# Recommendation tower with gathered embeddings, layer norms, feature interactions and an MLP

A Trainium2 kernel in raw Bass, and a series of changes to it. Each change is traced through the code, then its result is given.

The kernel takes 2048 samples in 16 tiles of 128, and `over_tiles` gives every engine but the sync engine a body for t = 0 to 17 whose flags `load`, `inter` and `top` keep three tiles at different stages. GPSIMD issues 26 indirect gathers a tile into `rows[0]` or `rows[1]`, by parity. The tensor engine transposes these rows and multiplies them by `gram`; VectorE and ScalarE turn the result into `row_r`, and `scale_rows` writes `scaled`, which `mix` reads. Later stages project and normalise the mixed rows, form pairwise interactions in `bank_z`, and run a linear layer and three dense layers. All ordering between engines comes from semaphores that the code increments and awaits by hand, with counts that grow over the tiles.

## The inputs

The reference program's inputs, by name, type and shape:

~~~text
r_dense_t: float32 [2048, 256]
ids: int32 [2048, 26]
tbl_0: float32 [1250, 64]
tbl_1: float32 [1000, 64]
tbl_2: float32 [12500, 64]
tbl_3: float32 [1250, 64]
tbl_4: float32 [125000, 64]
tbl_5: float32 [125000, 64]
tbl_6: float32 [125000, 64]
tbl_7: float32 [1000, 64]
tbl_8: float32 [12500, 64]
tbl_9: float32 [1000, 64]
tbl_10: float32 [1250, 64]
tbl_11: float32 [1250, 64]
tbl_12: float32 [12500, 64]
tbl_13: float32 [12500, 64]
tbl_14: float32 [1250, 64]
tbl_15: float32 [12500, 64]
tbl_16: float32 [12500, 64]
tbl_17: float32 [1250, 64]
tbl_18: float32 [1250, 64]
tbl_19: float32 [1250, 64]
tbl_20: float32 [1250, 64]
tbl_21: float32 [1250, 64]
tbl_22: float32 [1250, 64]
tbl_23: float32 [1250, 64]
tbl_24: float32 [1000, 64]
tbl_25: float32 [12500, 64]
W_top1: float32 [768, 512]
b_top1: float32 [512]
W_top2: float32 [512, 256]
b_top2: float32 [256]
W_top3: float32 [256, 1]
L0_rec_Wd: float32 [128, 256]
L0_rec_gd: float32 [128]
L0_rec_bd: float32 [128]
L0_rec_Ws: float32 [128, 64]
L0_rec_gs: float32 [128]
L0_rec_bs: float32 [128]
L0_rec_Wsi: float32 [32, 26]
L0_rec_gsi: float32 [32]
L0_rec_bsi: float32 [32]
L0_rec_Wl: float32 [512, 528]
L0_rec_gl: float32 [512]
L0_rec_bl: float32 [512]
~~~

## The kernel

This version passes the check below. Parts that the changes do not touch are left out, as marked.

~~~python
from contextlib import ExitStack
import numpy as np
import concourse.bass as bass
from concourse import mybir
F32 = mybir.dt.float32
F32R = mybir.dt.float32r
I32 = mybir.dt.int32
ALU = mybir.AluOpType
ACT = mybir.ActivationFunctionType
AX_X = mybir.AxisListType.X
P = 128
B = 2048
N_SP, D = 26, 64
D_DENSE = 256
E = 128
PROJ = 32
MAXD, USED = 512, 384
H1, H2 = 512, 256
EPS = 1e-5
TILE = 128
TILES = B // TILE
BLK = TILE // 2
CHUNKS = BLK * N_SP // P
GROUPS = [range(c, min(c + 4, CHUNKS)) for c in range(0, CHUNKS, 4)]
BANK = 512
SPB = BANK // PROJ
MIX_BANKS = BLK // SPB
QUAD = 4
OTHERS = QUAD + 1
ZCOLS = OTHERS + QUAD * PROJ
QUADS = TILE // QUAD
QPK = PROJ // 4
STEPS = QPK + 1
Y_PART = [0, 1, 2, 0]
ZBANKS = 4
ZBATCH = [3, 3, 2]
ZDVE = [1, 2, 1]
ZDVE_TILE = sum(n > 0 for n in ZDVE)
COLS = [("gd", 1), ("bd", 1), ("gsi_p", 1), ("bsi_p", 1), ("gsi_q", STEPS), ("bsi_q", STEPS), ("gl", 3), ("bl", 3),
        ("b1", 4), ("b2", 2)]
def chunk_windows():
    out, at = [], 0
    for c in range(CHUNKS):
        first, last = c * P // N_SP, (c * P + P - 1) // N_SP
        while first <= last:
            bank = first // SPB
# ... lines 47 to 51 left out
            first = end
    return out, at
def last_batch(j):
    return min(b for b in range(3) if sum(ZBATCH[:b + 1]) * ZBANKS * QUAD >= (j + 1) * 2 * SPB)
WINDOWS, WIN_COLS = chunk_windows()
def tower(nc, io):
    with ExitStack() as ctx:
        def sb(name, shape, dt=F32):
            return ctx.enter_context(nc.sbuf_tensor(name, shape, dt))
        def sem(name):
            return ctx.enter_context(nc.semaphore(name))
        bank_a, bank_b, bank_c, bank_d = (
            ctx.enter_context(nc.psum_tensor(f"bank_{n}", [P, BANK], F32)) for n in "abcd")
        bank_z = ctx.enter_context(nc.psum_tensor("bank_z", [P, ZBANKS, BANK], F32))
        ident = sb("ident", [P, P])
        ones = sb("ones", [P, P])
        eps = sb("eps", [P, 1])
        ids_all = sb("ids_all", [P, TILES * 2 * CHUNKS], I32)
        row_base = sb("row_base", [P, 2 * CHUNKS], I32)
        ws_t = sb("ws_t", [P, E])
        gs_row = sb("gs_row", [P, E])
# ... lines 73 to 98 left out
        sum_x = sb("sum_x", [P, B])
        ids = [sb(f"ids{i}", [P, 2 * CHUNKS], I32) for i in range(2)]
        rows = [sb(f"rows{i}", [P, CHUNKS, 2 * D]) for i in range(2)]
        rows_t = sb("rows_t", [P, CHUNKS, P])
        scaled = sb("scaled", [P, CHUNKS, 2 * D])
        row_var = sb("row_var", [P, 2 * CHUNKS])
        row_std = sb("row_std", [P, 2 * CHUNKS])
        row_r = sb("row_r", [P, 2 * CHUNKS])
        mixed = sb("mixed", [P, 2, 2, BANK], F32R)
        y = sb("y", [P, 3, 2, BANK])
        y_sq = sb("y_sq", [P, 2, 2, BANK])
        y_var = sb("y_var", [P, MIX_BANKS, 2 * SPB])
        y_std = sb("y_std", [P, MIX_BANKS, 2 * SPB])
        y_r = sb("y_r", [P, MIX_BANKS, 2 * SPB])
        r_vec = sb("r_vec", [P, QUADS, ZCOLS])
        zd = sb("zd", [P, STEPS, TILE])
        l_sq = sb("l_sq", [P, MAXD])
        l_var = sb("l_var", [P, 1])
        l_std = sb("l_std", [P, 1])
        l_r = sb("l_r", [P, 1])
        z_row = sb("z_row", [P, USED])
        z_t = sb("z_t", [P, 3, TILE])
        h1 = sb("h1", [P, 4, TILE])
        h2 = sb("h2", [P, 2, TILE])
        x_row = [sb(f"x_row{i}", [P, 4, E]) for i in range(2)]
        x_var = sb("x_var", [P, TILES])
        x_std = sb("x_std", [P, TILES])
        x_r = sb("x_r", [P, TILES])
        out_row = sb("out_row", [1, B])
        s_ids, s_small, s_wsi, s_wl, s_dense, s_top = (
            sem(n) for n in ("ids_loaded", "small_loaded", "wsi_loaded", "wl_loaded", "dense_loaded", "top_loaded"))
        gathered = [[sem(f"gathered_{parity}_{g}") for g in range(len(GROUPS))] for parity in ("even", "odd")]
        ids_ready = sem("ids_ready")
        ids_seen = sem("ids_seen")
        prep = sem("prep")
        pe_prep = sem("pe_prep")
        act_prep = sem("act_prep")
        fold_done = sem("fold_done")
        wl_scaled = sem("wl_scaled")
        wl_centred = sem("wl_centred")
        bl_done = sem("bl_done")
        sum_x_done = sem("sum_x_done")
        sum_x_kept = sem("sum_x_kept")
        x_squared = sem("x_squared")
        turned = sem("turned")
        turned_kept = sem("turned_kept")
        gram_done = sem("gram_done")
        quad_done = sem("quad_done")
        var_done = sem("var_done")
        rstd_done = sem("rstd_done")
        rows_scaled = sem("rows_scaled")
        row_std_done = sem("row_std_done")
        mix_done = sem("mix_done")
# ... lines 152 to 180 left out
        def z_moves(batch):
# ... lines 182 to 185 left out
            for j in range(QUAD):
                src = bank_z[PROJ * j:PROJ * (j + 1), :, 0:per_bank * ZCOLS]
                src = src.rearrange("p n (g c) -> p n g c", c=ZCOLS)
                def to(k, t0, t1, j=j):
                    v = zd[PROJ * k:PROJ * (k + 1), t0:t1, first:first + n]
                    return v.rearrange("p t (n g j) -> p n g j t", n=ZBANKS, j=QUAD)[:, :, :, j, :]
                for k in range(4):
                    c = OTHERS + PROJ * j + QPK * k
# ... lines 194 to 196 left out
            cut = 6 * (QUAD - ZDVE[batch])
            return out[:cut], out[cut:]
        prep_at = {}
        block = ctx.enter_context(nc.Block())
        def over_tiles(eng, body):
            body(0, 0, True, True, False, False)
            body(1, 1, True, True, True, False)
            body(2, 0, True, True, True, True)
            body(3, 1, True, True, True, True)
            with eng.Fori(2, TILES // 2 - 1) as i:
                body(i * 2, 0, True, True, True, True)
                body(i * 2 + 1, 1, True, True, True, True)
            body(TILES - 2, 0, True, True, True, True)
            body(TILES - 1, 1, False, True, True, True)
            body(TILES, 0, False, False, True, True)
            body(TILES + 1, 1, False, False, False, True)
        @block.vector
        def _(dve):
            count = [0]
            def step(ins, name=None):
                count[0] += 1
                ins.then_inc(prep, 1)
                if name:
                    assert name not in prep_at
                    prep_at[name] = count[0]
                dve.wait_ge(prep, count[0])
# ... lines 223 to 225 left out
            dve.wait_ge(s_small, 16 * 7)
            step(v.tensor_reduce(means[:, 0:1], ws_t[:], AX_X, ALU.add))
            step(v.tensor_scalar(means[:, 0:1], means[:, 0:1], -1.0 / E, None, ALU.mult))
            step(v.tensor_scalar(ws_t[:], ws_t[:], means[:, 0:1], None, ALU.add), "ws_centred")
            step(v.memset(gram[:], 0.0))
            step(v.tensor_tensor(gs_row[:], ws_t[:], gs_row[:], ALU.mult))
            step(v.tensor_copy(proj_hi[:], gs_row[:]))
            step(v.tensor_tensor(proj_lo[:], gs_row[:], proj_hi[:].bitcast(F32), ALU.subtract))
            dve.wait_ge(pe_prep, 1)
            step(v.tensor_copy(ws_e[:], bank_a[:, 0:P]), "ws_e")
            step(v.tensor_reduce(means[0:N_SP, 0:1], wsi_n[:], AX_X, ALU.add))
            step(v.tensor_scalar(means[0:N_SP, 0:1], means[0:N_SP, 0:1], -1.0 / PROJ, None, ALU.mult))
            step(v.tensor_scalar(wsi_n[:], wsi_n[:], means[0:N_SP, 0:1], None, ALU.add), "wsi_n")
# ... lines 239 to 259 left out
            def scale_x(j):
                four = slice(4 * j, 4 * j + 4)
                dve.wait_ge(act_prep, j + 1)
                step(v.reciprocal(x_r[:, four], x_std[:, four]))
                if j >= 2:
                    dve.wait_ge(pe_prep, 8 + j - 2)
                step(v.tensor_tensor(x_row[j % 2][:], bank_z[:, j, :].rearrange("b (t e) -> b t e", t=4),
                                     x_r[:, four].rearrange("b (t o) -> b t o", o=1).broadcast_to([P, 4, E]),
                                     ALU.mult), f"x_row{j}")
            def finish_x(j):
                dve.wait_ge(pe_prep, 8 + j)
                step(v.tensor_scalar(x_t[:, j * BANK:(j + 1) * BANK], bank_m[j % 2][:], col["gd"], col["bd"],
                                     ALU.mult, ALU.add), "end" if j == 3 else f"x{j}")
            scale_x(0)
            for j in range(3):
# ... lines 275 to 278 left out
            fw = fold_w[:, :, 0:64]
            step(v.tensor_tensor(fw, mask_a[:].rearrange("p (o n) -> p o n", o=1).broadcast_to([P, STEPS, 64]),
                                 bq.broadcast_to([P, STEPS, 64]), ALU.mult))
            step(v.scalar_tensor_tensor(out=fw, in0=mask_b[:], scalar=col["bsi_p"], in1=fw, op0=ALU.mult, op1=ALU.add))
            step(v.tensor_scalar(fold_w[:, :, 64:65], bq, col["bsi_p"], float(E), ALU.mult, ALU.mult))
            step(v.tensor_scalar(col["gsi_q"], col["gsi_q"], col["gsi_p"], None, ALU.mult), "fold_w")
            finish_x(3)
            def last_step_weights():
                dve.wait_ge(fold_done, 1)
                last = wl[:, QPK, :]
                step(v.tensor_scalar(last, last, col["gsi_q"][:, QPK:STEPS], None, ALU.mult))
                step(v.tensor_scalar(wl[3 * PROJ:P, QPK, :], bank_l[0:PROJ, :], col["gsi_p"][0:PROJ, :], None, ALU.mult))
                step(v.tensor_copy(wl[32:33, QPK, :], bank_l[32:33, :]))
                step(v.tensor_copy(wl[64:65, QPK, :], bank_l[64:65, :]))
                step(v.tensor_reduce(means[:, QPK:STEPS], last, AX_X, ALU.add))
            def top_weights():
                dve.wait_ge(bl_done, 1)
                step(v.tensor_tensor(b1[:], bank_w[:, 0:4], col["b1"], ALU.add))
                for c in range(3):
                    step(v.tensor_scalar(w1[:, c, :], w1[:, c, :], col["gl"][:, c:c + 1], None, ALU.mult),
                         "w1" if c == 2 else None)
            def linear_means():
                dve.wait_ge(wl_scaled, QPK)
                step(v.tensor_scalar(means[:, 0:STEPS], means[:, 0:STEPS], -1.0 / MAXD, None, ALU.mult), "wl_means")
            def tile_work(t, par, more, load, inter, top):
                def keep_z(batch):
                    if not ZDVE[batch]:
                        return
                    dve.wait_ge(z_done, 3 * (t - 1) + batch + 1)
                    if batch == 0 and top:
                        dve.wait_ge(l_done, t - 1)
                    for to, src in z_moves(batch)[1]:
                        ins = v.tensor_copy(to, src)
                    ins.then_inc(z_kept_dve, 1)
                def keep_low(j):
                    for blk in range(2):
                        own, other = slice(D * blk, D * (blk + 1)), slice(D * (1 - blk), D * (2 - blk))
                        dve.wait_ge(mix_hi, 8 * t + 2 * j + blk + 1)
                        if inter or j >= 2:
                            dve.wait_ge(y_done, 8 * t + 2 * j + blk - 3)
                        v.tensor_tensor(mixed[other, j % 2, blk, :], bank_m[j % 2][own, :],
                                        mixed[own, j % 2, blk, :].bitcast(F32), ALU.subtract).then_inc(mix_lo, 1)
                def keep_y(j):
                    for blk in range(2):
                        dve.wait_ge(y_done, 8 * t + 2 * j + blk + 1)
                        if j == 3:
                            dve.wait_ge(y_squared, 8 * t + blk + 1)
                            dve.wait_ge(r_ready, 4 * t + 1)
                        elif inter:
                            dve.wait_ge(y_squared, 8 * t)
                            dve.wait_ge(r_ready, 4 * t)
                        v.tensor_tensor(
                            y[:, Y_PART[j], blk, :].rearrange("e (s p) -> e s p", p=PROJ),
                            bank_g[blk][:].rearrange("e (s p) -> e s p", p=PROJ),
                            y_bias[:].rearrange("e (o p) -> e o p", o=1).broadcast_to([P, SPB, PROJ]),
                            ALU.add).then_inc(y_kept, 1)
                def y_mean_square(j):
                    dve.wait_ge(y_squared, 8 * t + 2 * j + 2)
                    if inter:
                        dve.wait_ge(y_std_done, 4 * (t - 1) + j + 1)
                    v.tensor_reduce(y_var[:, j, :], y_sq[:, j % 2, :, :].rearrange("e a (s p) -> e (a s) p", p=PROJ),
                                    AX_X, ALU.add).then_inc(y_var_done, 1)
                def y_scale(t, j, inter):
                    dve.wait_ge(y_std_done, 4 * t + j + 1)
                    if inter:
                        dve.wait_ge(r_ready, 4 * (t - 1) + j + 1)
                    v.reciprocal(y_r[:, j, :], y_std[:, j, :]).then_inc(y_r_done, 1)
                    dve.wait_ge(y_r_done, 4 * t + j + 1)
                    if inter:
                        dve.wait_ge(z_done, 3 * (t - 1) + last_batch(j) + 1)
                    for blk in range(2):
                        quad = (2 * j + blk) * (SPB // QUAD)
                        ins = v.tensor_tensor(
                            r_vec[:, quad:quad + SPB // QUAD, OTHERS:ZCOLS].rearrange("e g (s p) -> e g s p", p=PROJ),
                            y[:, Y_PART[j], blk, :].rearrange("e (g s p) -> e g s p", g=SPB // QUAD, p=PROJ),
                            y_r[:, j, blk * SPB:(blk + 1) * SPB].rearrange("e (g s o) -> e g s o", s=QUAD, o=1)
                            .broadcast_to([P, SPB // QUAD, QUAD, PROJ]), ALU.mult)
                    ins.then_inc(r_ready, 1)
                def square_form(g):
                    dve.wait_ge(gram_done, 4 * t + g + 1)
                    if inter:
                        dve.wait_ge(mix_done, 4 * t)
                    a, b = GROUPS[g][0], GROUPS[g][-1] + 1
                    v.tensor_tensor(scaled[:, a:b, :],
                                    bank_g[g % 2][:, 0:(b - a) * P].rearrange("p (c n) -> p c n", n=P),
                                    rows[par][:, a:b, :], ALU.mult).then_inc(quad_done, 1)
                def row_mean_square():
                    dve.wait_ge(quad_done, 4 * (t + 1))
                    if inter:
                        dve.wait_ge(row_std_done, t)
                    v.tensor_reduce(row_var[:], scaled[:].rearrange("p c (a d) -> p (c a) d", d=D), AX_X, ALU.add)\
                        .then_inc(var_done, 1)
                def row_reciprocal():
                    dve.wait_ge(row_std_done, t + 1)
                    if inter:
                        dve.wait_ge(rows_scaled, 4 * t)
                    v.reciprocal(row_r[:], row_std[:]).then_inc(rstd_done, 1)
                def scale_rows(groups):
                    dve.wait_ge(rstd_done, t + 1)
                    dve.wait_ge(var_done, t + 1)
                    for g in groups:
                        a, b = GROUPS[g][0], GROUPS[g][-1] + 1
                        v.tensor_tensor(scaled[:, a:b, :].rearrange("p c (a d) -> p (c a) d", d=D),
                                        rows[par][:, a:b, :].rearrange("p c (a d) -> p (c a) d", d=D),
                                        row_r[:, 2 * a:2 * b].rearrange("p (n o) -> p n o", o=1)
                                        .broadcast_to([P, 2 * (b - a), D]), ALU.mult).then_inc(rows_scaled, 1)
                def linear_reciprocal():
                    dve.wait_ge(l_std_done, t)
                    if top:
                        dve.wait_ge(z_scaled, t - 1)
                    v.reciprocal(l_r[:], l_std[:]).then_inc(l_r_done, 1)
                if load:
                    square_form(0)
                    square_form(1)
                    square_form(2)
                    square_form(3)
                    row_mean_square()
                    row_reciprocal()
                    scale_rows([0])
                if inter:
                    keep_z(0)
                if load:
                    scale_rows([1])
                    scale_rows([2])
                    keep_low(0)
                if inter:
                    y_scale(t - 1, 3, top)
                if load:
                    scale_rows([3])
                    keep_y(0)
                if inter:
                    keep_z(1)
                if load:
                    y_mean_square(0)
                    keep_low(1)
                if inter:
                    keep_z(2)
                if load and not inter:
                    last_step_weights()
                if load:
                    keep_y(1)
                    keep_low(2)
                    keep_low(3)
                    keep_y(2)
                    y_mean_square(1)
                    y_scale(t, 0, inter)
                    y_mean_square(2)
                    keep_y(3)
                    y_scale(t, 1, inter)
                    y_mean_square(3)
                if inter:
                    linear_reciprocal()
                if load:
                    y_scale(t, 2, inter)
                if inter and not top:
                    top_weights()
                if load and not inter:
                    linear_means()
            over_tiles(dve, tile_work)
        @block.sync
        def _(sp):
            for dst, src in ((ids_all, "ids"), (row_base, "row_base")):
                sp.dma_start(dst[:], io[src]).then_inc(s_ids, 16)
            for dst, src in ((ws_t, "ws_t"), (gs_row, "gs_row"), (ident, "ident"), (cols, "cols"),
                             (wd_t, "wd_t"), (wsi_n, "wsi_n"), (bs_row, "bs_row")):
                sp.dma_start(dst[:], io[src]).then_inc(s_small, 16)
            sp.dma_start(dense_t[:], io["dense_t"]).then_inc(s_dense, 16)
            sp.dma_start(wsi_b[:], io["wsi_b"]).then_inc(s_wsi, 16)
            for dst, src in ((wl, "wl"), (mask_a, "mask_a"), (mask_b, "mask_b")):
                sp.dma_start(dst[:], io[src]).then_inc(s_wl, 16)
            for dst, src in ((w1, "w1"), (w2, "w2"), (w3, "w3")):
                sp.dma_start(dst[:], io[src]).then_inc(s_top, 16)
            sp.wait_ge(out_kept, TILES)
            sp.dma_start(io["out"].rearrange("b o -> o b"), out_row[:]).then_inc(stored, 16)
            sp.wait_ge(stored, 16)
        @block.gpsimd
        def _(pool):
            pool.wait_ge(s_ids, 32)
            def gather(t, par, more, load, inter, top):
                if not load:
                    return
                if top:
                    pool.wait_ge(rows_scaled, len(GROUPS) * (t - 1))
                if top:
                    for g in range(len(GROUPS)):
                        pool.wait_ge(gathered[par][g], (t - par) * (16 * len(GROUPS[g])))
                nc.gpsimd.tensor_tensor(ids[par][:], ids_all[:, bass.ds(t * (2 * CHUNKS), 2 * CHUNKS)],
                                        row_base[:], ALU.add).then_inc(ids_ready, 1)
                pool.wait_ge(ids_ready, t + 1)
                pool.sem_inc(ids_seen, 1)
                for n in range(2 * CHUNKS):
                    c, blk = divmod(n, 2)
                    nc.gpsimd.indirect_dma_start(
                        rows[par][:, c, D * blk:D * (blk + 1)], None, io["table"],
                        bass.IndirectOffsetOnAxis(ap=ids[par][:, n:n + 1], axis=0)).then_inc(gathered[par][c // len(GROUPS[0])], 16)
            over_tiles(pool, gather)
        @block.tensor
        def _(pe):
            pe.wait_ge(s_small, 16 * 7)
            pe.wait_ge(prep, prep_at["ws_centred"])
            pe.transpose(bank_a[:, 0:P], ws_t[:], ident[:]).then_inc(pe_prep, 1)
            pe.wait_ge(prep, prep_at["ws_e"])
            pe.matmul(bank_b[:, 0:P], ws_e[:], ws_e[:], start=True, stop=True).then_inc(pe_prep, 1)
            pe.wait_ge(prep, prep_at["wsi_n"])
            pe.matmul(bank_c[:, 0:PROJ], bs_row[:], wsi_n[:], start=True, stop=True).then_inc(pe_prep, 1)
            pe.wait_ge(s_dense, 16)
            pe.wait_ge(prep, prep_at["wd_centred"])
            for j in range(4):
                for n in range(4):
                    first = (4 * j + n) * TILE
                    for i in range(2):
                        mm = pe.matmul(bank_z[:, j, n * E:(n + 1) * E], dense_t[:, i, first:first + TILE], wd_t[:, i, :],
                                       start=(i == 0), stop=(i == 1))
                mm.then_inc(pe_prep, 1)
            for j in range(4):
                pe.wait_ge(prep, prep_at[f"x_row{j}"])
                if j < 2:
                    pe.wait_ge(prep, prep_at["ws_e"])
                else:
                    pe.wait_ge(prep, prep_at[f"x{j - 2}"])
                for n in range(4):
                    mm = pe.transpose(bank_m[j % 2][:, n * TILE:(n + 1) * TILE], x_row[j % 2][:, n, :], ident[:])
                mm.then_inc(pe_prep, 1)
            pe.wait_ge(prep, prep_at["end"])
            def fold(steps):
                for t in steps:
                    mm = pe.matmul(bank_l[0:65, :], fold_w[:, t, :], wl[:, t, :], start=(t == 0), stop=(t == STEPS - 1))
                if steps[-1] == STEPS - 1:
                    mm.then_inc(fold_done, 1)
            def add_up_x(j):
                if j:
                    pe.wait_ge(sum_x_kept, j)
                pe.matmul(bank_w, ones[:], x_t[:, j * BANK:(j + 1) * BANK], start=True, stop=True)\
                    .then_inc(sum_x_done, 1)
            def fold_bl():
                pe.wait_ge(s_top, 16 * 3)
                pe.wait_ge(sum_x_kept, 4)
                for k in range(4):
                    for c in range(3):
                        mm = pe.matmul(bank_w[:, k:k + 1], w1[:, c, k * P:(k + 1) * P], col["bl"][:, c:c + 1],
                                       start=(c == 0), stop=(c == 2))
                mm.then_inc(bl_done, 1)
            def tile_work(t, par, more, load, inter, top):
                def turn(t, par, g):
                    pe.wait_ge(gathered[par][g], (t - par + 2) * (16 * len(GROUPS[g])))
                    if g == 0 and inter:
                        z_banks_free(3)
                    if g >= 2:
                        pe.wait_ge(turned_kept, 4 * t + g - 1)
                    for n, c in enumerate(GROUPS[g]):
                        mm = pe.transpose(bank_t[g % 2][:, n * P:(n + 1) * P], rows[par][:, c, :], ident[:])
                    mm.then_inc(turned, 1)
                def gram_product(t, g):
                    pe.wait_ge(turned_kept, 4 * t + g + 1)
                    if g == 0 and not (isinstance(t, int) and t == 0):
                        pe.wait_ge(y_kept, 8 * t)
                    if g >= 2:
                        pe.wait_ge(quad_done, 4 * t + g - 1)
                    for n, c in enumerate(GROUPS[g]):
                        mm = pe.matmul(bank_g[g % 2][:, n * P:(n + 1) * P], rows_t[:, c, :], gram[:],
                                       start=True, stop=True)
                    mm.then_inc(gram_done, 1)
                def z_banks_free(batches):
                    pe.wait_ge(z_kept_act, 3 * (t - 1) + batches)
                    if any(ZDVE[:batches]):
                        pe.wait_ge(z_kept_dve, ZDVE_TILE * (t - 1) + sum(n > 0 for n in ZDVE[:batches]))
                def interact(batch):
                    if batch == 0:
                        pe.wait_ge(x_placed, t)
                        if not top:
                            pe.wait_ge(sum_x_kept, 4)
                        if load:
                            pe.wait_ge(turned_kept, 4 * (t + 1))
                        if top:
                            pe.wait_ge(z_kept, t - 1)
                            if not (isinstance(t, int) and t == 2):
                                pe.wait_ge(out_kept, t - 2)
                    else:
                        z_banks_free(batch)
                    pe.wait_ge(r_ready, 4 * (t - 1) + -(-sum(ZBATCH[:batch + 1]) * ZBANKS * QUAD // (2 * SPB)))
                    per_bank = ZBATCH[batch]
                    first = sum(ZBATCH[:batch]) * ZBANKS
                    for n in range(per_bank * ZBANKS):
                        mm = pe.matmul(bank_z[:, n // per_bank, (n % per_bank) * ZCOLS:(n % per_bank + 1) * ZCOLS],
                                       r_vec[:, first + n, OTHERS:ZCOLS], r_vec[:, first + n, :], start=True, stop=True)
                    mm.then_inc(z_done, 1)
                def linear(steps):
                    if steps[0] == 0:
                        z_banks_free(3)
                        pe.wait_ge(sumx_placed, t)
                        if not top:
                            pe.wait_ge(wl_centred, 1)
                    for s in steps:
                        mm = pe.matmul(bank_l, zd[:, s, :], wl[:, s, :], start=(s == 0), stop=(s == STEPS - 1))
                    if steps[-1] == STEPS - 1:
                        mm.then_inc(l_done, 1)
                def turn_z():
                    pe.wait_ge(z_scaled, t)
                    for c in range(3):
                        mm = pe.transpose(bank_l[:, c * P:(c + 1) * P], z_row[:, c * P:(c + 1) * P], ident[:])
                    mm.then_inc(z_turned, 1)
                def mix(j):
                    pe.wait_ge(rows_scaled, 4 * t + j + 1)
                    if j < 2 and inter:
                        pe.wait_ge(mix_lo, 8 * t)
                    if j == 1 and top:
                        pe.wait_ge(h1_kept, t - 1)
                    if j >= 2:
                        pe.wait_ge(mix_lo, 8 * t + 2 * (j - 1))
                    wins = [w for w in WINDOWS if w[3] == j]
                    for n, (c, s0, k, _, w0) in enumerate(wins):
                        o = (s0 - j * SPB) * PROJ
                        mm = pe.matmul(bank_m[j % 2][:, o:o + k * PROJ], scaled[:, c, :], wsi_b[:, w0:w0 + k, :],
                                       start=(n == 0), stop=(n == len(wins) - 1), skip_group_check=True)
                    mm.then_inc(mix_done, 1)
                def project(j):
                    for blk in range(2):
                        pe.wait_ge(mix_lo, 8 * t + 2 * j + blk + 1)
                        if j == 0:
                            pe.wait_ge(quad_done, 4 * (t + 1))
                        else:
                            pe.wait_ge(y_kept, 8 * t + 2 * (j - 1) + blk + 1)
                        pe.matmul(bank_g[blk][:], proj_hi[:], mixed[:, j % 2, blk, :], start=True, stop=False)
                        pe.matmul(bank_g[blk][:], proj_lo[:], mixed[:, j % 2, blk, :], start=False, stop=True)\
                            .then_inc(y_done, 1)
                def first_layer(k):
                    if k == 0:
                        if isinstance(t, int) and t == 2:
                            pe.wait_ge(prep, prep_at["w1"])
                        pe.wait_ge(z_kept, t - 1)
                        if load:
                            pe.wait_ge(mix_lo, 8 * t)
                        else:
                            pe.wait_ge(h1_kept, t - 2)
                    dense = [dense_t[:, i, bass.ds((t - 2) * TILE, TILE)] for i in range(2)]
                    for c in range(5):
                        mm = pe.matmul(bank_d[:, k * TILE:(k + 1) * TILE], w1[:, c, k * P:(k + 1) * P],
                                       z_t[:, c, :] if c < 3 else dense[c - 3], start=(c == 0), stop=(c == 4))
                    if k == 3:
                        mm.then_inc(h1_done, 1)
                def second_layer():
                    pe.wait_ge(h1_kept, t - 1)
                    if inter:
                        z_banks_free(3)
                    for k in range(2):
                        for c in range(4):
                            mm = pe.matmul(bank_w[:, k * TILE:(k + 1) * TILE], w2[:, c, k * P:(k + 1) * P], h1[:, c, :],
                                           start=(c == 0), stop=(c == 3))
                    mm.then_inc(h2_done, 1)
                def third_layer():
                    pe.wait_ge(h2_kept, t - 1)
                    for c in range(2):
                        mm = pe.matmul(bank_w[0:1, 0:TILE], w3[:, c:c + 1], h2[:, c, :], start=(c == 0), stop=(c == 1))
                    mm.then_inc(out_done, 1)
                if load:
                    if not inter:
                        for g in range(len(GROUPS)):
                            turn(t, par, g)
                        gram_product(t, 0)
                        gram_product(t, 1)
# ... lines 639 to 644 left out
                if top:
                    first_layer(1)
                if load and not inter:
                    fold(range(0, 1))
                    fold(range(1, 6))
                if load:
                    mix(0)
                if top:
                    first_layer(2)
                if load and not inter:
                    add_up_x(0)
                if top:
# ... lines 657 to 661 left out
                if load:
                    mix(1)
                if load and not inter:
                    fold(range(6, STEPS))
                if load:
# ... lines 667 to 672 left out
                if more:
                    turn(t + 1, 1 - par, 0)
                if inter:
                    linear(range(0, 1))
                if load and not inter:
                    add_up_x(1)
                if load:
                    project(2)
                if more:
                    turn(t + 1, 1 - par, 1)
                if inter:
                    linear(range(1, 3))
                if load and not inter:
                    add_up_x(2)
                if inter:
# ... lines 688 to 715 left out
        def _(act):
            act.wait_ge(prep, prep_at["constants"])
            for j in range(4):
# ... lines 719 to 725 left out
                nc.scalar.activation(x_std[:, 4 * j:4 * j + 4], x_var[:, 4 * j:4 * j + 4], ACT.Sqrt, bias=eps[:],
                                     scale=1.0 / E).then_inc(act_prep, 1)
            act.wait_ge(prep, prep_at["end"])
            def keep_sum_x(j):
                act.wait_ge(sum_x_done, j + 1)
                nc.scalar.copy(sum_x[PROJ:PROJ + 1, j * BANK:(j + 1) * BANK], bank_w[PROJ:PROJ + 1, :])\
                    .then_inc(sum_x_kept, 1)
            def scale_linear(steps):
                if steps[0] == 0:
                    act.wait_ge(fold_done, 1)
                for t in steps:
                    nc.scalar.activation(wl[:, t, :], wl[:, t, :], ACT.Copy, scale=col["gsi_q"][:, t:t + 1],
                                         accum_out=means[:, t:t + 1]).then_inc(wl_scaled, 1)
            def centre_linear():
                act.wait_ge(prep, prep_at["wl_means"])
                act.wait_ge(wl_scaled, QPK)
                for t in range(STEPS):
                    ins = nc.scalar.activation(wl[:, t, :], wl[:, t, :], ACT.Identity, bias=means[:, t:t + 1])
                ins.then_inc(wl_centred, 1)
            def tile_work(t, par, more, load, inter, top):
                def keep_z(batch):
                    act.wait_ge(z_done, 3 * (t - 1) + batch + 1)
                    if batch == 0 and top:
                        act.wait_ge(l_done, t - 1)
                    for to, src in z_moves(batch)[0]:
                        ins = nc.scalar.copy(to, src)
                    ins.then_inc(z_kept_act, 1)
                def square(j):
                    for blk in range(2):
                        act.wait_ge(y_kept, 8 * t + 2 * j + blk + 1)
                        if blk == 0 and (inter or j >= 2):
                            act.wait_ge(y_var_done, 4 * t + j - 1)
                        nc.scalar.activation(y_sq[:, j % 2, blk, :], y[:, Y_PART[j], blk, :], ACT.Square)\
                            .then_inc(y_squared, 1)
                def y_root(t, j, inter):
                    act.wait_ge(y_var_done, 4 * t + j + 1)
                    if inter:
                        act.wait_ge(y_r_done, 4 * (t - 1) + j + 1)
                    nc.scalar.activation(y_std[:, j, :], y_var[:, j, :], ACT.Sqrt, bias=eps[:], scale=1.0 / PROJ)\
                        .then_inc(y_std_done, 1)
                def keep_high(j):
                    act.wait_ge(mix_done, 4 * t + j + 1)
                    for blk in range(2):
                        if inter or j >= 2:
                            act.wait_ge(y_done, 8 * t + 2 * j + blk - 3)
                        own = slice(D * blk, D * (blk + 1))
                        nc.scalar.copy(mixed[own, j % 2, blk, :], bank_m[j % 2][own, :]).then_inc(mix_hi, 1)
                def relu_1():
                    act.wait_ge(h1_done, t - 1)
                    if not (isinstance(t, int) and t == 2):
                        act.wait_ge(h2_done, t - 2)
                    for k in range(4):
                        ins = nc.scalar.activation(h1[:, k, :], bank_d[:, k * TILE:(k + 1) * TILE], ACT.Relu,
                                                   bias=b1[:, k:k + 1])
                    ins.then_inc(h1_kept, 1)
                def relu_2():
                    act.wait_ge(h2_done, t - 1)
                    if not (isinstance(t, int) and t == 2):
                        act.wait_ge(out_done, t - 2)
                    for k in range(2):
                        ins = nc.scalar.activation(h2[:, k, :], bank_w[:, k * TILE:(k + 1) * TILE], ACT.Relu,
                                                   bias=col["b2"][:, k:k + 1])
                    ins.then_inc(h2_kept, 1)
                def keep_out():
                    act.wait_ge(out_done, t - 1)
                    nc.scalar.copy(out_row[:, bass.ds((t - 2) * TILE, TILE)], bank_w[0:1, 0:TILE]).then_inc(out_kept, 1)
                def keep_turned(t, g):
                    act.wait_ge(turned, 4 * t + g + 1)
                    if not (isinstance(t, int) and t == 0):
                        act.wait_ge(gram_done, 4 * (t - 1) + g + 1)
                    cs = GROUPS[g]
                    nc.scalar.copy(rows_t[:, cs[0]:cs[-1] + 1, :],
                                   bank_t[g % 2][:, 0:len(cs) * P].rearrange("p (c n) -> p c n", n=P))\
                        .then_inc(turned_kept, 1)
                def row_root():
                    act.wait_ge(var_done, t + 1)
                    if inter:
                        act.wait_ge(rstd_done, t)
                    nc.scalar.activation(row_std[:], row_var[:], ACT.Sqrt, bias=eps[:]).then_inc(row_std_done, 1)
                def place_sum_x():
                    if top:
                        act.wait_ge(l_done, t - 1)
                    nc.scalar.copy(zd[PROJ:PROJ + 1, STEPS - 1, :],
                                   sum_x[PROJ:PROJ + 1, bass.ds((t - 1) * TILE, TILE)]).then_inc(sumx_placed, 1)
                def place_x():
                    if inter:
                        act.wait_ge(z_done, 3 * t)
                    nc.scalar.copy(r_vec[:, :, 0:QUAD], x_t[:, bass.ds(t * TILE, TILE)].rearrange("p (g j) -> p g j", j=QUAD))\
                        .then_inc(x_placed, 1)
                def linear_root():
                    act.wait_ge(l_done, t)
                    nc.scalar.activation(l_sq[:], bank_l, ACT.Square, accum_out=l_var[:]).then_inc(l_var_done, 1)
                    act.wait_ge(l_var_done, t)
                    if top:
                        act.wait_ge(l_r_done, t - 1)
                    nc.scalar.activation(l_std[:], l_var[:], ACT.Sqrt, bias=eps[:], scale=1.0 / MAXD)\
                        .then_inc(l_std_done, 1)
                def scale_z():
                    act.wait_ge(l_r_done, t)
                    if top:
                        act.wait_ge(z_turned, t - 1)
                    nc.scalar.activation(z_row[:], bank_l[:, 0:USED], ACT.Copy, scale=l_r[:]).then_inc(z_scaled, 1)
                def keep_turned_z():
                    act.wait_ge(z_turned, t)
                    if top:
                        act.wait_ge(h1_done, t - 1)
                    nc.scalar.copy(z_t[:], bank_l[:, 0:USED].rearrange("p (c b) -> p c b", c=3)).then_inc(z_kept, 1)
# ... lines 833 to 901 left out
def column(a, n=1):
    return np.asarray(a).reshape(n, P).T
def laid_out(x):
# ... lines 905 to 937 left out
    cols = {
        "gd": column(x["L0_rec_gd"]), "bd": column(x["L0_rec_bd"]),
        "gsi_p": np.tile(gsi, 4)[:, None], "bsi_p": np.tile(bsi, 4)[:, None],
# ... lines 941 to 965 left out
def kernel(**inputs):
    import concourse.bacc as bacc
    from concourse.bass_utils import run_bass_kernel_spmd
    nc = bacc.Bacc("TRN2", target_bir_lowering=False, num_devices=1)
    arrays = laid_out(inputs)
    io = {name: nc.dram_tensor(f"in_{name}", a.shape, mybir.dt.from_np(a.dtype), kind="ExternalInput").ap()
          for name, a in arrays.items()}
    io["out"] = nc.dram_tensor("out", (B, 1), F32, kind="ExternalOutput").ap()
    tower(nc, io)
    r = run_bass_kernel_spmd(nc, [{f"in_{name}": a for name, a in arrays.items()}], core_ids=[0])
    return r.results[0]["out"]
~~~

## The check

Each version is built for the chip and then run in the instruction-level simulator with its race detector on. The run must end, and the outputs must be finite and agree with the reference within bounds. A version can fail by a data race (a PSUM bank conflict among them), a semaphore race, a deadlock, NaN or inf, wrong values, a read of memory that it has not written, or a refusal by the build. The simulator fills memory that was never written with NaN and refuses most reads of bytes that still belong to an earlier tile.

## Change 1, to the kernel above

This one passes the check and is taken as given; some later changes start from it.

~~~diff
--- before.py
+++ after.py
@@ -22,6 +22,7 @@
 BLK = TILE // 2
 CHUNKS = BLK * N_SP // P
 GROUPS = [range(c, min(c + 4, CHUNKS)) for c in range(0, CHUNKS, 4)]
+SLOTS = 2 * CHUNKS
 BANK = 512
 SPB = BANK // PROJ
 MIX_BANKS = BLK // SPB
@@ -127,7 +128,7 @@
         out_row = sb("out_row", [1, B])
         s_ids, s_small, s_wsi, s_wl, s_dense, s_top = (
             sem(n) for n in ("ids_loaded", "small_loaded", "wsi_loaded", "wl_loaded", "dense_loaded", "top_loaded"))
-        gathered = [[sem(f"gathered_{parity}_{g}") for g in range(len(GROUPS))] for parity in ("even", "odd")]
+        gathered = [[sem(f"gathered_{parity}_{k}") for k in range(SLOTS)] for parity in ("even", "odd")]
         ids_ready = sem("ids_ready")
         ids_seen = sem("ids_seen")
         prep = sem("prep")
~~~

## Change 2, on top of change 1

~~~diff
--- before.py
+++ after.py
@@ -22,7 +22,8 @@
 BLK = TILE // 2
 CHUNKS = BLK * N_SP // P
 GROUPS = [range(c, min(c + 4, CHUNKS)) for c in range(0, CHUNKS, 4)]
-SLOTS = 2 * CHUNKS
+SLOTS = 2 * len(GROUPS[0])
+SLOT_TILE = [len(range(k, 2 * CHUNKS, SLOTS)) for k in range(SLOTS)]
 BANK = 512
 SPB = BANK // PROJ
 MIX_BANKS = BLK // SPB
@@ -461,8 +462,8 @@
                 if top:
                     pool.wait_ge(rows_scaled, len(GROUPS) * (t - 1))
                 if top:
-                    for g in range(len(GROUPS)):
-                        pool.wait_ge(gathered[par][g], (t - par) * (16 * len(GROUPS[g])))
+                    for k in range(SLOTS):
+                        pool.wait_ge(gathered[par][k], (t - par) * 8)
                 nc.gpsimd.tensor_tensor(ids[par][:], ids_all[:, bass.ds(t * (2 * CHUNKS), 2 * CHUNKS)],
                                         row_base[:], ALU.add).then_inc(ids_ready, 1)
                 pool.wait_ge(ids_ready, t + 1)
@@ -471,7 +472,7 @@
                     c, blk = divmod(n, 2)
                     nc.gpsimd.indirect_dma_start(
                         rows[par][:, c, D * blk:D * (blk + 1)], None, io["table"],
-                        bass.IndirectOffsetOnAxis(ap=ids[par][:, n:n + 1], axis=0)).then_inc(gathered[par][c // len(GROUPS[0])], 16)
+                        bass.IndirectOffsetOnAxis(ap=ids[par][:, n:n + 1], axis=0)).then_inc(gathered[par][n % SLOTS], 16)
             over_tiles(pool, gather)
         @block.tensor
         def _(pe):
@@ -521,7 +522,8 @@
                 mm.then_inc(bl_done, 1)
             def tile_work(t, par, more, load, inter, top):
                 def turn(t, par, g):
-                    pe.wait_ge(gathered[par][g], (t - par + 2) * (16 * len(GROUPS[g])))
+                    for k in range(2 * len(GROUPS[g])):
+                        pe.wait_ge(gathered[par][k], (t - par) * (8 * SLOT_TILE[k]) + 16 * (g + 1))
                     if g == 0 and inter:
                         z_banks_free(3)
                     if g >= 2:
~~~

The change cuts `SLOTS` to eight, spreads the gathers over `gathered[par][n % SLOTS]`, and rewrites the waits of `gather` and `turn` for these counts. Two things are to be checked: whether `gather`'s wait for `(t - par) * 8` covers every earlier increment of each `gathered[par][k]`, and whether the count in `turn` is reached only once the chunks of group `g` have landed in `rows`.

A tile issues gathers n = 0 to 25, and `n % SLOTS` with `SLOTS` = 8 sends four of them to semaphores 0 and 1 and three to each of 2 to 7. One tile thus adds 64 or 48. At t = 2 `gather` waits for `(t - par) * 8` = 16, which does not cover these increments. That shortfall is met second: `pool.wait_ge(rows_scaled, len(GROUPS) * (t - 1))` stands before it, and its 4 increments need tile 0 to have gone through `turn`, `square_form` and `scale_rows`.

In tile 0 with g = 0, `turn` waits for `gathered[0][0]` to reach `16 * (g + 1)` = 16. Gathers 0, 8, 16 and 24 each add 16 to that semaphore, and the loop over n issues them without a wait between them.

The Trainium skill, page "DMA: Bandwidth & Descriptors", states that the engines of a transfer post their increments independently, and that a later transfer sharing the semaphore can fill the count. So 16 can be reached while gather 0 is still writing `rows[0]`. The wait has several possible producers, which is a semaphore race, and the transposes may read stale rows.

Verdict: it fails with a semaphore race.

Result: the version failed with a semaphore race.

~~~text
SemaphoreRace: PE (I-2348) waits for semaphore $106 gathered_even_0 >= 16, which can be met by Pool (I-1546) (incremented it to 16) and also by Pool (I-1618) (incremented it to 64): on hardware the wait may pass after either.
~~~

## Change 3, on top of change 1

~~~diff
--- before.py
+++ after.py
@@ -22,7 +22,8 @@
 BLK = TILE // 2
 CHUNKS = BLK * N_SP // P
 GROUPS = [range(c, min(c + 4, CHUNKS)) for c in range(0, CHUNKS, 4)]
-SLOTS = 2 * CHUNKS
+SLOTS = 2 * len(GROUPS[0])
+SLOT_TILE = [len(range(k, 2 * CHUNKS, SLOTS)) for k in range(SLOTS)]
 BANK = 512
 SPB = BANK // PROJ
 MIX_BANKS = BLK // SPB
@@ -461,8 +462,8 @@
                 if top:
                     pool.wait_ge(rows_scaled, len(GROUPS) * (t - 1))
                 if top:
-                    for g in range(len(GROUPS)):
-                        pool.wait_ge(gathered[par][g], (t - par) * (16 * len(GROUPS[g])))
+                    for k in range(SLOTS):
+                        pool.wait_ge(gathered[par][k], (t - par) * (8 * SLOT_TILE[k]))
                 nc.gpsimd.tensor_tensor(ids[par][:], ids_all[:, bass.ds(t * (2 * CHUNKS), 2 * CHUNKS)],
                                         row_base[:], ALU.add).then_inc(ids_ready, 1)
                 pool.wait_ge(ids_ready, t + 1)
@@ -471,7 +472,7 @@
                     c, blk = divmod(n, 2)
                     nc.gpsimd.indirect_dma_start(
                         rows[par][:, c, D * blk:D * (blk + 1)], None, io["table"],
-                        bass.IndirectOffsetOnAxis(ap=ids[par][:, n:n + 1], axis=0)).then_inc(gathered[par][c // len(GROUPS[0])], 16)
+                        bass.IndirectOffsetOnAxis(ap=ids[par][:, n:n + 1], axis=0)).then_inc(gathered[par][n % SLOTS], 16)
             over_tiles(pool, gather)
         @block.tensor
         def _(pe):
@@ -521,7 +522,8 @@
                 mm.then_inc(bl_done, 1)
             def tile_work(t, par, more, load, inter, top):
                 def turn(t, par, g):
-                    pe.wait_ge(gathered[par][g], (t - par + 2) * (16 * len(GROUPS[g])))
+                    for k in range(2 * len(GROUPS[g])):
+                        pe.wait_ge(gathered[par][k], (t - par) * (8 * SLOT_TILE[k]) + 16 * (g + 1))
                     if g == 0 and inter:
                         z_banks_free(3)
                     if g >= 2:
~~~

The change cuts `SLOTS` to eight, sends gather `n` to `gathered[par][n % SLOTS]`, and makes `gather` and `turn` count with `SLOT_TILE`. Two things are to be checked: whether `turn`'s threshold on `gathered[par][k]` is reached only once group `g`'s own transfers have landed, and whether `gather`'s threshold equals all increments of the earlier tiles of that parity.

With `SLOTS` = 8, semaphore k receives gathers k, k + 8 and k + 16, and for k = 0 and 1 also k + 24. Groups 0 to 2 hold gathers 8g to 8g + 7 and group 3 holds 24 and 25, so `(t - par) * (8 * SLOT_TILE[k]) + 16 * (g + 1)` assumes that the gathers of one semaphore finish one after another. `for n in range(2 * CHUNKS):` issues all 26 with no wait between them. In tile 0, group 0, `turn` asks `gathered[0][0]` for 16, and gathers 0, 8, 16 and 24 can each supply it.

The Trainium skill, page "DMA: Bandwidth & Descriptors", says that only the full 16 means that all data landed, and that two transfers in flight on one semaphore mix their increments. The threshold can therefore pass with gather 0 unfinished, and the transposes read `rows[0]` too early.

In `gather` at t = 2 the threshold is 8 * 2 * 4 = 64 for k = 0 and 1, and 8 * 2 * 3 = 48 for the others. That is everything tile 0 adds, so this count is exact. It separates tiles of one parity, not the gathers inside a tile, so the semaphore race in `turn` remains.

Verdict: it fails with a semaphore race.

Result: the version failed with a semaphore race.

~~~text
SemaphoreRace: PE (I-2350) waits for semaphore $106 gathered_even_0 >= 16, which can be met by Pool (I-1546) (incremented it to 16) and also by Pool (I-1618) (incremented it to 64): on hardware the wait may pass after either.
~~~

## Change 4, to the kernel above

~~~diff
--- before.py
+++ after.py
@@ -371,7 +371,7 @@
                 def row_reciprocal():
                     dve.wait_ge(row_std_done, t + 1)
                     if inter:
-                        dve.wait_ge(rows_scaled, 4 * t)
+                        dve.wait_ge(rows_scaled, CHUNKS * t)
                     v.reciprocal(row_r[:], row_std[:]).then_inc(rstd_done, 1)
                 def scale_rows(groups):
                     dve.wait_ge(rstd_done, t + 1)
@@ -381,7 +381,7 @@
                         v.tensor_tensor(scaled[:, a:b, :].rearrange("p c (a d) -> p (c a) d", d=D),
                                         rows[par][:, a:b, :].rearrange("p c (a d) -> p (c a) d", d=D),
                                         row_r[:, 2 * a:2 * b].rearrange("p (n o) -> p n o", o=1)
-                                        .broadcast_to([P, 2 * (b - a), D]), ALU.mult).then_inc(rows_scaled, 1)
+                                        .broadcast_to([P, 2 * (b - a), D]), ALU.mult).then_inc(rows_scaled, b - a)
                 def linear_reciprocal():
                     dve.wait_ge(l_std_done, t)
                     if top:
@@ -394,7 +394,8 @@
                     square_form(3)
                     row_mean_square()
                     row_reciprocal()
-                    scale_rows([0])
+                if load and not inter:
+                    scale_rows(range(len(GROUPS)))
                 if inter:
                     keep_z(0)
                 if load:
@@ -404,7 +405,6 @@
                 if inter:
                     y_scale(t - 1, 3, top)
                 if load:
-                    scale_rows([3])
                     keep_y(0)
                 if inter:
                     keep_z(1)
@@ -454,23 +454,40 @@
         @block.gpsimd
         def _(pool):
             pool.wait_ge(s_ids, 32)
+            def scale_chunk(c, par):
+                nc.gpsimd.tensor_tensor(scaled[:, c, :].rearrange("p (a d) -> p a d", d=D),
+                                        rows[par][:, c, :].rearrange("p (a d) -> p a d", d=D),
+                                        row_r[:, 2 * c:2 * c + 2].rearrange("p (n o) -> p n o", o=1)
+                                        .broadcast_to([P, 2, D]), ALU.mult).then_inc(rows_scaled, 1)
             def gather(t, par, more, load, inter, top):
-                if not load:
-                    return
                 if top:
-                    pool.wait_ge(rows_scaled, len(GROUPS) * (t - 1))
-                if top:
+                    if isinstance(t, int) and t == 2:
+                        pool.wait_ge(rows_scaled, CHUNKS)
+                    else:
+                        pool.wait_ge(rstd_done, t - 1)
                     for g in range(len(GROUPS)):
                         pool.wait_ge(gathered[par][g], (t - par) * (16 * len(GROUPS[g])))
-                nc.gpsimd.tensor_tensor(ids[par][:], ids_all[:, bass.ds(t * (2 * CHUNKS), 2 * CHUNKS)],
-                                        row_base[:], ALU.add).then_inc(ids_ready, 1)
-                pool.wait_ge(ids_ready, t + 1)
-                pool.sem_inc(ids_seen, 1)
-                for n in range(2 * CHUNKS):
-                    c, blk = divmod(n, 2)
-                    nc.gpsimd.indirect_dma_start(
-                        rows[par][:, c, D * blk:D * (blk + 1)], None, io["table"],
-                        bass.IndirectOffsetOnAxis(ap=ids[par][:, n:n + 1], axis=0)).then_inc(gathered[par][c // len(GROUPS[0])], 16)
+                if load:
+                    nc.gpsimd.tensor_tensor(ids[par][:], ids_all[:, bass.ds(t * (2 * CHUNKS), 2 * CHUNKS)],
+                                            row_base[:], ALU.add).then_inc(ids_ready, 1)
+                scale = top and not (isinstance(t, int) and t == 2)
+                if scale:
+                    scale_chunk(0, par)
+                if load:
+                    pool.wait_ge(ids_ready, t + 1)
+                for c in range(CHUNKS):
+                    if scale:
+                        if c + 1 < CHUNKS:
+                            scale_chunk(c + 1, par)
+                        pool.wait_ge(rows_scaled, CHUNKS * (t - 2) + c + 1)
+                    if load:
+                        if scale or c == 0:
+                            pool.sem_inc(ids_seen, 1)
+                        for blk in range(2):
+                            n = 2 * c + blk
+                            nc.gpsimd.indirect_dma_start(
+                                rows[par][:, c, D * blk:D * (blk + 1)], None, io["table"],
+                                bass.IndirectOffsetOnAxis(ap=ids[par][:, n:n + 1], axis=0)).then_inc(gathered[par][c // len(GROUPS[0])], 16)
             over_tiles(pool, gather)
         @block.tensor
         def _(pe):
@@ -578,7 +595,7 @@
                         mm = pe.transpose(bank_l[:, c * P:(c + 1) * P], z_row[:, c * P:(c + 1) * P], ident[:])
                     mm.then_inc(z_turned, 1)
                 def mix(j):
-                    pe.wait_ge(rows_scaled, 4 * t + j + 1)
+                    pe.wait_ge(rows_scaled, CHUNKS * t + GROUPS[j][-1] + 1)
                     if j < 2 and inter:
                         pe.wait_ge(mix_lo, 8 * t)
                     if j == 1 and top:
~~~

The change counts `rows_scaled` in chunks, has GPSIMD run `scale_chunk` for tiles after the first, and edits the `scale_rows` calls on VectorE. Two things are to be checked: whether `scale_rows` and `scale_chunk` together raise `rows_scaled` by exactly `CHUNKS` per tile, and whether each chunk of `scaled` has only one writer per tile, finished before `mix` reads it.

In tile 0 `load` is true and `inter` false, so VectorE runs `scale_rows(range(len(GROUPS)))`, and `.then_inc(rows_scaled, b - a)` adds 4 + 4 + 4 + 1 = 13. The body still holds `scale_rows([1])` and `scale_rows([2])` under a later `if load:`, which add 8 more. Tile 0 thus gives 21, and each later tile gives 13 from `scale_chunk` plus 8. `mix(0)` of tile 1 waits for 13 + 4 = 17, which tile 0 alone exceeds.

Chunks 4 to 7 of `scaled` are written in tile 0 by the first call and again by `scale_rows([1])`. `keep_z(0)` between them is skipped. The second call waits for `rstd_done` and `var_done`, both already met before the first write, and neither is raised by it. No wait covers that first write, so the two writes of the same bytes are unordered: a data race.

Both writes store the same products while `rows[0]` is intact, so this overlap alone would not harm a chip. The surplus count and the second writer beside GPSIMD would, but they take effect from tile 1, after this pair. The extra calls of tile 0 also read `rows[0]` after 13 has released the gathers of tile 2, but the two writes conflict whatever those gathers do.

Verdict: it fails with a data race.

Result: the version failed with a data race.

~~~text
RaceCondition: Single-core race (core 0)
WRITE(scaled) without proper synchronization with prior op WRITE(scaled) which is DVE instruction #50, but this WRITE is only synchronized with DVE instructions through #48.
Prior Instruction I-167 : DVE TensorTensor out=[dt.float32@scaled_set+512:[[1664, 128], [1, 512]]] in=[dt.float32@rows0_set+512:[[1664, 128], [1, 512]], dt.float32@row_r_set+8:[[26, 128], [1, 8], [0, 64]]] op=AluOpType.mult  update:S[rows_scaled]+=4
Current Instruction I-172 : DVE TensorTensor out=[dt.float32@scaled_set+512:[[1664, 128], [1, 512]]] in=[dt.float32@rows0_set+512:[[1664, 128], [1, 512]], dt.float32@row_r_set+8:[[26, 128], [1, 8], [0, 64]]] op=AluOpType.mult  update:S[rows_scaled]+=4
~~~

## Change 5, to the kernel above

~~~diff
--- before.py
+++ after.py
@@ -371,17 +371,8 @@
                 def row_reciprocal():
                     dve.wait_ge(row_std_done, t + 1)
                     if inter:
-                        dve.wait_ge(rows_scaled, 4 * t)
+                        dve.wait_ge(rows_scaled, CHUNKS * t)
                     v.reciprocal(row_r[:], row_std[:]).then_inc(rstd_done, 1)
-                def scale_rows(groups):
-                    dve.wait_ge(rstd_done, t + 1)
-                    dve.wait_ge(var_done, t + 1)
-                    for g in groups:
-                        a, b = GROUPS[g][0], GROUPS[g][-1] + 1
-                        v.tensor_tensor(scaled[:, a:b, :].rearrange("p c (a d) -> p (c a) d", d=D),
-                                        rows[par][:, a:b, :].rearrange("p c (a d) -> p (c a) d", d=D),
-                                        row_r[:, 2 * a:2 * b].rearrange("p (n o) -> p n o", o=1)
-                                        .broadcast_to([P, 2 * (b - a), D]), ALU.mult).then_inc(rows_scaled, 1)
                 def linear_reciprocal():
                     dve.wait_ge(l_std_done, t)
                     if top:
@@ -394,17 +385,13 @@
                     square_form(3)
                     row_mean_square()
                     row_reciprocal()
-                    scale_rows([0])
                 if inter:
                     keep_z(0)
                 if load:
-                    scale_rows([1])
-                    scale_rows([2])
                     keep_low(0)
                 if inter:
                     y_scale(t - 1, 3, top)
                 if load:
-                    scale_rows([3])
                     keep_y(0)
                 if inter:
                     keep_z(1)
@@ -454,23 +441,36 @@
         @block.gpsimd
         def _(pool):
             pool.wait_ge(s_ids, 32)
+            def scale_chunk(c, par):
+                nc.gpsimd.tensor_tensor(scaled[:, c, :].rearrange("p (a d) -> p a d", d=D),
+                                        rows[par][:, c, :].rearrange("p (a d) -> p a d", d=D),
+                                        row_r[:, 2 * c:2 * c + 2].rearrange("p (n o) -> p n o", o=1)
+                                        .broadcast_to([P, 2, D]), ALU.mult).then_inc(rows_scaled, 1)
             def gather(t, par, more, load, inter, top):
-                if not load:
-                    return
-                if top:
-                    pool.wait_ge(rows_scaled, len(GROUPS) * (t - 1))
-                if top:
+                if top:
+                    pool.wait_ge(rstd_done, t - 1)
                     for g in range(len(GROUPS)):
                         pool.wait_ge(gathered[par][g], (t - par) * (16 * len(GROUPS[g])))
-                nc.gpsimd.tensor_tensor(ids[par][:], ids_all[:, bass.ds(t * (2 * CHUNKS), 2 * CHUNKS)],
-                                        row_base[:], ALU.add).then_inc(ids_ready, 1)
-                pool.wait_ge(ids_ready, t + 1)
-                pool.sem_inc(ids_seen, 1)
-                for n in range(2 * CHUNKS):
-                    c, blk = divmod(n, 2)
-                    nc.gpsimd.indirect_dma_start(
-                        rows[par][:, c, D * blk:D * (blk + 1)], None, io["table"],
-                        bass.IndirectOffsetOnAxis(ap=ids[par][:, n:n + 1], axis=0)).then_inc(gathered[par][c // len(GROUPS[0])], 16)
+                if load:
+                    nc.gpsimd.tensor_tensor(ids[par][:], ids_all[:, bass.ds(t * (2 * CHUNKS), 2 * CHUNKS)],
+                                            row_base[:], ALU.add).then_inc(ids_ready, 1)
+                if top:
+                    scale_chunk(0, par)
+                if load:
+                    pool.wait_ge(ids_ready, t + 1)
+                for c in range(CHUNKS):
+                    if top:
+                        if c + 1 < CHUNKS:
+                            scale_chunk(c + 1, par)
+                        pool.wait_ge(rows_scaled, CHUNKS * (t - 2) + c + 1)
+                    if load:
+                        if top or c == 0:
+                            pool.sem_inc(ids_seen, 1)
+                        for blk in range(2):
+                            n = 2 * c + blk
+                            nc.gpsimd.indirect_dma_start(
+                                rows[par][:, c, D * blk:D * (blk + 1)], None, io["table"],
+                                bass.IndirectOffsetOnAxis(ap=ids[par][:, n:n + 1], axis=0)).then_inc(gathered[par][c // len(GROUPS[0])], 16)
             over_tiles(pool, gather)
         @block.tensor
         def _(pe):
@@ -578,7 +578,7 @@
                         mm = pe.transpose(bank_l[:, c * P:(c + 1) * P], z_row[:, c * P:(c + 1) * P], ident[:])
                     mm.then_inc(z_turned, 1)
                 def mix(j):
-                    pe.wait_ge(rows_scaled, 4 * t + j + 1)
+                    pe.wait_ge(rows_scaled, CHUNKS * t + GROUPS[j][-1] + 1)
                     if j < 2 and inter:
                         pe.wait_ge(mix_lo, 8 * t)
                     if j == 1 and top:
~~~

The change removes `scale_rows` from VectorE and lets GPSIMD scale each tile by `scale_chunk`, chunk by chunk, while it gathers two tiles ahead. Two things are to be checked: whether GPSIMD's wait on `rstd_done` can always be met before another engine needs its `rows_scaled` increments, and whether each chunk of `rows[par]` has been read by all its readers before its new gather starts.

`pool.wait_ge(rstd_done, t - 1)` needs `row_reciprocal` of tile t - 2. That step needs rows which GPSIMD gathered in `gather(t - 2)`, and `rows_scaled` at 13 * (t - 2), which covers tiles up to t - 3, the last of them scaled in `gather(t - 1)`. Both come earlier in GPSIMD's own program. VectorE raises `rstd_done` before its `keep_low(0)` depends, through `mix_hi` and `mix`, on that tile's increments, so no circle forms. `over_tiles` runs to t = 17 and scaling stands under `if top:`, outside `if load:`, so tiles 0 to 15 each get 13.

A chunk of `rows[par]` is read by the transposes in `turn`, by `square_form` and by `scale_chunk`. `rstd_done` follows `var_done`, which follows `quad_done` at 4 * (t - 1), then `gram_done` and `turned`, so the first two readers have finished.

The gathers of chunk c stand behind `pool.wait_ge(rows_scaled, CHUNKS * (t - 2) + c + 1)`. `scale_chunk(c + 1, par)` is already issued, but the Trainium skill, page "TensorE: Matmul & The Clock Gate", calls GPSIMD strict FIFO per core, so chunk c finishes first and the count means its read is over.

Verdict: it passes the check.

Result: the version passed the check.

## Change 6, on top of change 5

~~~diff
--- before.py
+++ after.py
@@ -373,6 +373,15 @@
                     if inter:
                         dve.wait_ge(rows_scaled, CHUNKS * t)
                     v.reciprocal(row_r[:], row_std[:]).then_inc(rstd_done, 1)
+                def scale_rows(groups):
+                    dve.wait_ge(rstd_done, t + 1)
+                    dve.wait_ge(var_done, t + 1)
+                    for g in groups:
+                        a, b = GROUPS[g][0], GROUPS[g][-1] + 1
+                        v.tensor_tensor(scaled[:, a:b, :].rearrange("p c (a d) -> p (c a) d", d=D),
+                                        rows[par][:, a:b, :].rearrange("p c (a d) -> p (c a) d", d=D),
+                                        row_r[:, 2 * a:2 * b].rearrange("p (n o) -> p n o", o=1)
+                                        .broadcast_to([P, 2 * (b - a), D]), ALU.mult).then_inc(rows_scaled, b - a)
                 def linear_reciprocal():
                     dve.wait_ge(l_std_done, t)
                     if top:
@@ -385,6 +394,8 @@
                     square_form(3)
                     row_mean_square()
                     row_reciprocal()
+                if load and not inter:
+                    scale_rows(range(len(GROUPS)))
                 if inter:
                     keep_z(0)
                 if load:
@@ -448,23 +459,27 @@
                                         .broadcast_to([P, 2, D]), ALU.mult).then_inc(rows_scaled, 1)
             def gather(t, par, more, load, inter, top):
                 if top:
-                    pool.wait_ge(rstd_done, t - 1)
+                    if isinstance(t, int) and t == 2:
+                        pool.wait_ge(rows_scaled, CHUNKS)
+                    else:
+                        pool.wait_ge(rstd_done, t - 1)
                     for g in range(len(GROUPS)):
                         pool.wait_ge(gathered[par][g], (t - par) * (16 * len(GROUPS[g])))
                 if load:
                     nc.gpsimd.tensor_tensor(ids[par][:], ids_all[:, bass.ds(t * (2 * CHUNKS), 2 * CHUNKS)],
                                             row_base[:], ALU.add).then_inc(ids_ready, 1)
-                if top:
+                scale = top and not (isinstance(t, int) and t == 2)
+                if scale:
                     scale_chunk(0, par)
                 if load:
                     pool.wait_ge(ids_ready, t + 1)
                 for c in range(CHUNKS):
-                    if top:
+                    if scale:
                         if c + 1 < CHUNKS:
                             scale_chunk(c + 1, par)
                         pool.wait_ge(rows_scaled, CHUNKS * (t - 2) + c + 1)
                     if load:
-                        if top or c == 0:
+                        if scale or c == 0:
                             pool.sem_inc(ids_seen, 1)
                         for blk in range(2):
                             n = 2 * c + blk
~~~

The change has VectorE scale all groups of the first tile with `scale_rows`, and leaves `scale_chunk` on GPSIMD for the later tiles. Two things are to be checked: whether the increments of `rows_scaled` from VectorE and GPSIMD come in an order that gives every wait its meaning, and whether the wait at `t == 2` protects `rows[0]` until its last read.

Only tile 0 has `load` without `inter`. There `scale_rows(range(len(GROUPS)))` adds 4, 4, 4 and 1 on VectorE, a strict FIFO queue, so the waits of `mix` for 4, 8, 12 and 13 each mean whole groups. `scale` is false at t = 2, so GPSIMD's first `scale_chunk` is in `gather(3)`, for tile 1. By then GPSIMD has passed `pool.wait_ge(rows_scaled, CHUNKS)` in `gather(2)`, so all 13 VectorE increments precede its own. From there `gather(3)` to `gather(17)` add 13 each for tiles 1 to 15, and the waits inside `gather(3)` begin at 13 * 1 + 0 + 1 = 14.

In tile 0 the readers of `rows[0]` are the transposes of `turn`, `square_form` and `scale_rows`. A value of 13 means that the last `scale_rows` multiply has ended. `scale_rows` itself waits for `rstd_done` and `var_done`, which follow `quad_done` at 4, and each `square_form` follows `gram_done` and so `turned`.

The wait at t = 2 stands before the addition into `ids[0]` and before every gather of tile 2, so no byte of `rows[0]` is replaced while a reader is left.

Verdict: it passes the check.

Result: the version passed the check.

## Change 7, on top of change 1

~~~diff
--- before.py
+++ after.py
@@ -461,8 +461,8 @@
                 if top:
                     pool.wait_ge(rows_scaled, len(GROUPS) * (t - 1))
                 if top:
-                    for g in range(len(GROUPS)):
-                        pool.wait_ge(gathered[par][g], (t - par) * (16 * len(GROUPS[g])))
+                    for k in range(SLOTS):
+                        pool.wait_ge(gathered[par][k], (t - par) * 8)
                 nc.gpsimd.tensor_tensor(ids[par][:], ids_all[:, bass.ds(t * (2 * CHUNKS), 2 * CHUNKS)],
                                         row_base[:], ALU.add).then_inc(ids_ready, 1)
                 pool.wait_ge(ids_ready, t + 1)
@@ -471,7 +471,7 @@
                     c, blk = divmod(n, 2)
                     nc.gpsimd.indirect_dma_start(
                         rows[par][:, c, D * blk:D * (blk + 1)], None, io["table"],
-                        bass.IndirectOffsetOnAxis(ap=ids[par][:, n:n + 1], axis=0)).then_inc(gathered[par][c // len(GROUPS[0])], 16)
+                        bass.IndirectOffsetOnAxis(ap=ids[par][:, n:n + 1], axis=0)).then_inc(gathered[par][n], 16)
             over_tiles(pool, gather)
         @block.tensor
         def _(pe):
@@ -521,7 +521,8 @@
                 mm.then_inc(bl_done, 1)
             def tile_work(t, par, more, load, inter, top):
                 def turn(t, par, g):
-                    pe.wait_ge(gathered[par][g], (t - par + 2) * (16 * len(GROUPS[g])))
+                    for k in range(2 * GROUPS[g][0], 2 * GROUPS[g][-1] + 2):
+                        pe.wait_ge(gathered[par][k], (t - par) * 8 + 16)
                     if g == 0 and inter:
                         z_banks_free(3)
                     if g >= 2:
~~~

The change gives each gather of a tile its own semaphore `gathered[par][n]` and makes `gather` and `turn` wait on these one by one. Two things are to be checked: whether `(t - par) * 8` is what each semaphore holds once all earlier tiles of that parity have landed, and whether the range of `k` in `turn` covers exactly the gathers of group `g`.

`gathered[par][n]` is incremented by 16 once per tile, and n = 0 to 25 matches `SLOTS` = 2 * 13 = 26. Before tile t there were (t - par) / 2 tiles of its parity, so each semaphore holds (t - par) / 2 * 16 = `(t - par) * 8` once all have landed: 16 at t = 2 and 112 at t = 15. Nothing more has been issued on that parity at this point, so reaching the value means every earlier transfer is complete, and the loop over `range(SLOTS)` asks all 26.

`c, blk = divmod(n, 2)` makes chunk c own gathers 2c and 2c + 1. `range(2 * GROUPS[g][0], 2 * GROUPS[g][-1] + 2)` gives 0 to 7, 8 to 15, 16 to 23 and 24 to 25, which are the gathers of the four groups.

The threshold `(t - par) * 8 + 16` adds one full transfer. The next increment of that semaphore belongs to tile t + 2, and `gather` issues it only after `rows_scaled` reaches 4 * (t + 1), which needs tile t to have been turned, squared and scaled. One transfer alone can meet each wait.

Verdict: it passes the check.

Result: the version passed the check.

## Change 8, on top of change 6

~~~diff
--- before.py
+++ after.py
@@ -371,7 +371,7 @@
                 def row_reciprocal():
                     dve.wait_ge(row_std_done, t + 1)
                     if inter:
-                        dve.wait_ge(rows_scaled, CHUNKS * t)
+                        dve.wait_ge(rows_scaled, 4 * t)
                     v.reciprocal(row_r[:], row_std[:]).then_inc(rstd_done, 1)
                 def scale_rows(groups):
                     dve.wait_ge(rstd_done, t + 1)
~~~

The change lowers the count that `row_reciprocal` awaits on `rows_scaled` from `CHUNKS * t` to `4 * t`. Two things are to be checked: whether every read of `row_r` by `scale_rows` or `scale_chunk` for the previous tile ends before `v.reciprocal` overwrites it, and whether the `mix_done` wait in `square_form` is met only after `rows_scaled` has reached `CHUNKS * t`.

`v.reciprocal(row_r[:], row_std[:])` overwrites `row_r`, which `scale_rows` reads for tile 0 and `scale_chunk` for each later tile. Its own wait now asks for 4 * t, which at t = 1 is 4 of 13 and covers group 0 alone. Before it, however, the VectorE body runs four `square_form` calls, each with `dve.wait_ge(mix_done, 4 * t)` when `inter` is true. VectorE passes these before it comes to the reciprocal, so the reads are over if `mix_done` implies them.

`mix(j)` adds one to `mix_done`, four a tile, so 4 * t includes `mix(3)` of tile t - 1. That call waits for `CHUNKS * t + GROUPS[j][-1] + 1` with its own tile number, which is 13 * (t - 1) + 13 = 13 * t. Tiles 0 to t - 1 add exactly 13 each: 4 + 4 + 4 + 1 by `scale_rows`, then 13 by `scale_chunk`.

Increments of tile t cannot stand in for them. Its `scale_chunk` runs in `gather(t + 2)`, behind `rstd_done` at t + 1, which this very reciprocal raises. So every read of the old `row_r` has finished, and the lowered wait is already met when reached.

Verdict: it passes the check.

Result: the version passed the check.
